# A change to a kernel

A Trainium2 kernel in raw Bass. Each change is traced through the code before it is run; then its result is given, and at the end why.

## The inputs

From the reference program:

~~~python
kernel_name = 'mk_prb_d1_jaxref_r4_0c5936'
_drawn_inputs = setup_inputs
def setup_inputs(seed: int=0):
    np.random.seed(seed)
    _w = jnp.asarray
    def _L0_attn_setup():
        import jax, jax.numpy as jnp
        import numpy as np
        HIDDEN = 512
        KEY = 512
        EPS = 1e-05
        key = jax.random.key(seed)
        k1, k2, k3 = jax.random.split(key, 3)
        B, S = (4, 512)
        x = jax.random.normal(k1, (B, S, HIDDEN), dtype=jnp.float32)
        bq = 1.0 / np.sqrt(HIDDEN)
        qkv = jax.random.uniform(k2, (HIDDEN, KEY * 3), minval=-bq, maxval=bq, dtype=jnp.float32)
        bo = 1.0 / np.sqrt(KEY)
        o_proj = jax.random.uniform(k3, (KEY, HIDDEN), minval=-bo, maxval=bo, dtype=jnp.float32)
        gamma = jnp.ones((HIDDEN,), dtype=jnp.float32)
        beta = jnp.zeros((HIDDEN,), dtype=jnp.float32)
        return {'x': x, 'qkv': qkv, 'o_proj': o_proj, 'gamma': gamma, 'beta': beta}
    _L0_attn_in = _L0_attn_setup()
    def _L0_ffn_setup():
        import jax, jax.numpy as jnp
        import numpy as np
        def _sparsify_2to4(h):
            B, S, I = h.shape
            g = h.reshape(B, S, I // 4, 4)
            a = jnp.abs(g)
            _, idx = jax.lax.top_k(a, 2)
            pos = jnp.arange(4)
            mask = (pos == idx[..., 0:1]) | (pos == idx[..., 1:2])
            return (g * mask.astype(g.dtype)).reshape(B, S, I)
        key = jax.random.key(seed)
        k1, k2, k3, k4 = jax.random.split(key, 4)
        B, S, H, I = (4, 512, 512, 2048)
        x = jax.random.normal(k1, (B, S, H), dtype=jnp.float32)
        w_gate = jax.random.normal(k2, (H, I), dtype=jnp.float32) / np.sqrt(H)
        w_up = jax.random.normal(k3, (H, I), dtype=jnp.float32) / np.sqrt(H)
        w_down = jax.random.normal(k4, (I, H), dtype=jnp.float32) / np.sqrt(I)
        return {'x': x, 'w_gate': w_gate, 'w_up': w_up, 'w_down': w_down}
    _L0_ffn_in = _L0_ffn_setup()
    _d = {'L0_attn_x': _L0_attn_in['x'], 'L0_attn_qkv': _L0_attn_in['qkv'], 'L0_attn_o_proj': _L0_attn_in['o_proj'], 'L0_attn_gamma': _L0_attn_in['gamma'], 'L0_attn_beta': _L0_attn_in['beta'], 'L0_ffn_w_gate': _L0_ffn_in['w_gate'], 'L0_ffn_w_up': _L0_ffn_in['w_up'], 'L0_ffn_w_down': _L0_ffn_in['w_down']}
    _x0 = _d['L0_attn_x']
    _d['L0_attn_x'] = jax.random.normal(jax.random.fold_in(jax.random.key(seed), 1), (1, 2048, 512), dtype=_x0.dtype)
    del _x0
    return _d
def setup_inputs(seed=0):
    import zlib
    import numpy as np
    out = dict(_drawn_inputs(seed))
    spreads = {'L0_attn_gamma': (1.0, 0.6), 'L0_attn_beta': (0.0, 0.526)}
    factors = {'L0_attn_qkv': 3.124, 'L0_attn_o_proj': 2.993}
    for name, (base, spread) in spreads.items():
        noise = np.random.default_rng([zlib.crc32(name.encode()), seed]).standard_normal(out[name].shape)
        drawn = base * np.exp(spread * noise) if base else spread * noise
        out[name] = jnp.asarray(drawn.astype(out[name].dtype))
    for name, factor in factors.items():
        out[name] = (out[name] * factor).astype(out[name].dtype)
    return out
~~~

## The kernel

This version passes the check below. Parts that the changes do not touch are left out, as marked.

~~~python
import concourse.bass as bass
from concourse import mybir
from contextlib import ExitStack
ALU = mybir.AluOpType
ACT = mybir.ActivationFunctionType
AX = mybir.AxisListType
F32 = mybir.dt.float32
F32R = mybir.dt.float32r
BF16 = mybir.dt.bfloat16
P = 128
W = 512
EPS = 1e-5
# ... lines 13 to 15 left out
NOP = 7
def attention_ffn(nc, x, x_t, qkv_t, o_proj, gamma, beta, w_units, w_down, out):
    _, S, D = x.shape
    KT = D // P
    NT = S // P
    NCH = S // W
    TC = W // P
    G = 4
    NJ = w_down.shape[0] // (G * P)
# ... lines 25 to 28 left out
    xt_chunks = x_t.rearrange("(k p) (c w) -> c p k w", p=P, w=W)
# ... lines 30 to 36 left out
    NQ = 2 * NJ
    NWU = NQ * 4
    NDU = NJ * 2
    NU = NWU + NDU
    wop_dram = nc.dram_tensor("w_operands", (NWU, P, 2 * NOP * P), F32, kind="Internal").ap()
    dwop_dram = nc.dram_tensor("down_operands", (NJ, 2, P, 2 * 2 * D), F32, kind="Internal").ap()
    def fills(kind, n):
# ... lines 44 to 96 stand in the diff
            return 12
# ... lines 98 to 117 stand in the diff
        ng = len(key_tiles(i))
        return range(0, min(HEAD, ng)) if kind == "head" else range(HEAD, ng)
    for kind, n, k in steps:
        if kind == "row_turn":
            turn_no[kind, n] = len(turn_no)
        elif kind in ("head", "attend"):
# ... lines 124 to 126 left out
        elif kind == "scores":
            for g in range(len(key_tiles(n))):
                prod_no[kind, n, g] = len(prod_no)
# ... lines 130 to 136 stand in the diff
        KB = 1024
        base = (nc.sbuf_base + 31) // 32 * 32
        def at(name, offset, shape, dt):
            return nc.alloc_sbuf_tensor_at(name, shape, dt, offset=base + offset)
        bank = [ctx.enter_context(nc.psum_tensor(f"bank{b}", [P, W], F32)) for b in range(8)]
        prod_bank, turn_bank, o_bank = bank[0:4], bank[4:7], bank[7]
        row_bank = [bank[6], bank[7], bank[4], bank[5]]
# ... lines 144 to 150 stand in the diff
        mu_hi, mu_lo = at("mu_hi", 128 * KB, [P, KT, W], F32R), at("mu_lo", 136 * KB, [P, KT, W], F32R)
        vo_hi, vo_lo = at("vo_hi", 144 * KB, [P, KT, W], F32R), at("vo_lo", 152 * KB, [P, KT, W], F32R)
        zg_hi, zg_lo = at("zg_hi", 160 * KB, [P, KT, W], F32R), at("zg_lo", 168 * KB, [P, KT, W], F32R)
        raw = at("raw", 176 * KB, [P, 2, G * W], F32)
        rows = at("rows", 192 * KB, [P, 2, W], F32)
        pT_hi, pT_lo = at("pT_hi", 196 * KB, [P, PT_RING, W], F32R), at("pT_lo", 200 * KB, [P, PT_RING, W], F32R)
        first_raw = at("first_raw", 144 * KB, [P, 2, G * W], F32)
        xw = at("xw", 80 * KB, [P, TC, D], F32)
# ... lines 159 to 169 stand in the diff
        beats_a, beats_b = at("beats_a", 56 * KB, [P, 2, W], BF16), at("beats_b", 58 * KB, [P, 2, W], BF16)
        beats_c, pair_sum = at("beats_c", 60 * KB, [P, 2, W], BF16), at("pair_sum", 62 * KB, [P, 2, W], BF16)
# ... lines 172 to 177 stand in the diff
        hs_lo = [at(f"hs_lo{r}", o * KB, [P, W], F32R) for r, o in enumerate((156, 158, 92, 94))]
        last_mag = [at(f"last_mag{i}", o * KB, [P, G, W], F32) for i, o in enumerate((128, 64))]
        last_hi = [at(f"last_hi{i}", (o + 8) * KB, [P, G, W], F32R) for i, o in enumerate((128, 64))]
        last_lo = [[at(f"last_lo{i}_{r}", (o + 16 + 2 * r) * KB, [P, W], F32R) for r in range(G)] for i, o in enumerate((128, 64))]
        hid_a = [at(f"hid_a{i}", (176 + 2 * i) * KB, [P, W], F32) for i in range(6)]
# ... lines 183 to 204 left out
        affine_loaded = sem("affine_loaded")
        xw_loaded, xt_loaded = sem("xw_loaded"), [sem(f"xt_loaded{c}") for c in range(NCH)]
        row_stat_stored, spread_loaded = sem("row_stat_stored"), sem("spread_loaded")
        xn_stored = [sem(f"xn_stored{c}") for c in range(NCH)]
        w_loaded = [[sem(f"{m}_loaded{k}") for k in range(KT)] for m in ("wq", "wk", "wv", "wo")]
        w_hi_ready = [sem(f"{m}_hi_ready") for m in ("wq", "wk", "wv", "wo")]
        w_ready = [sem(f"{m}_ready") for m in ("wq", "wk", "wv", "wo")]
        wv_early_ready = sem("wv_early_ready")
        resid_stored = sem("resid_stored")
        rows_loaded = [sem("rows_loaded0"), sem("rows_loaded1")]
        consts_ready, pool_step = sem("consts_ready"), sem("pool_step")
        stats_ready, rstd_ready, rstd2_ready, scale_ready = sem("stats_ready"), sem("rstd_ready"), sem("rstd2_ready"), sem("scale_ready")
        rows_wide_ready, rows_turned = sem("rows_wide_ready"), sem("rows_turned")
        xn_ready, xh_scaled, xh_affine, xh_hi_ready, xh_ready = (sem(n) for n in ("xn_ready", "xh_scaled", "xh_affine", "xh_hi_ready", "xh_ready"))
        turn_full, turn_hi, turn_free = sem("turn_full"), sem("turn_hi"), sem("turn_free")
# ... lines 220 to 226 stand in the diff
        wset_loaded = [sem("wset0_loaded"), sem("wset1_loaded")]
        dw_loaded, acc_loaded, out_stored = sem("dw_loaded"), sem("acc_loaded"), sem("out_stored")
        full = [sem("gate_full"), sem("up_full")]
        kept = [sem("gate_kept"), sem("up_kept")]
        summed = [sem("gate_summed"), sem("up_summed")]
        silu_ready, hid_ready, mag_ready = sem("silu_ready"), sem("hid_ready"), sem("mag_ready")
        pick_step, picked, hs_hi_ready, hs_ready = sem("pick_step"), sem("picked"), sem("hs_hi_ready"), sem("hs_ready")
        last_hs_ready = sem("last_hs_ready")
        down_full, added = sem("down_full"), sem("added")
        PICK = 11
        X_ORDER = (B11, B21, T2, T3, T1, B22, T4)
        F_P1, F_P2, F_P6, F_P7, F_P5, F_P3, F_P4, FILLS = 1, 2, 3, 4, 5, 6, 7, 7
        N_Q = 2 * NQ
        ND = N_Q
# ... lines 241 to 243 left out
        def pool_splits(m, k):
            return m == 2 and k in (0, KT - 1)
        def split_done(m, k):
            if pool_splits(m, k):
                return wv_early_ready, 1 if k == 0 else 2
# ... lines 249 to 260 stand in the diff
        def b_tile(n, r):
            return hid_b[(2 * n + r) % 8]
        def unit_of(d, r):
# ... lines 264 to 269 stand in the diff
            return hs_hi if i < ND - 2 else last_hi[i - (ND - 2)]
        def hs_lo_at(i):
            return hs_lo if i < ND - 2 else last_lo[i - (ND - 2)]
        def down_bank(i, t):
            return bank[((6, 7, 2, 3), (0, 1, 4, 5), (6, 7, 2, 3))[i - (ND - 3)][t] if i >= ND - 3 else 6 + (TC * i + t) % 2]
# ... lines 275 to 279 left out
        def _(sp):
# ... lines 281 to 283 left out
            sp.dma_start(xw[:], x_chunks[0]).then_inc(xw_loaded, 16)
            sp.dma_start(gamma_t[:], gamma).then_inc(affine_loaded, 16)
            sp.dma_start(beta_t[:], beta).then_inc(affine_loaded, 16)
# ... lines 287 to 316 stand in the diff
                    sp.dma_start(dst[:, 0, :], stage_of(d_hi, u)[:].bitcast(F32).rearrange("p r d -> p (r d)")).then_inc(unit_stored[s], 16)
                    sp.dma_start(dst[:, 1, :], stage_of(d_lo, u)[:].bitcast(F32).rearrange("p r d -> p (r d)")).then_inc(unit_stored[s], 16)
                else:
                    dst = wop_dram[u].rearrange("p (h x) -> p h x", h=2)
                    sp.dma_start(dst[:, 0, :], stage_of(u_hi, u)[:].bitcast(F32).rearrange("p o i -> p (o i)")).then_inc(unit_stored[s], 16)
                    sp.dma_start(dst[:, 1, :], stage_of(u_lo, u)[:].bitcast(F32).rearrange("p o i -> p (o i)")).then_inc(unit_stored[s], 16)
            def load_X(p, o, k0, c):
                sp.dma_start(X_raw[o][:], xn_dram[c, k0:k0 + 2].rearrange("k p w -> p k w")).then_inc(X_loaded[3 if o == T3 else o], 16)
            def load_set(n):
                q = n % NQ
                for m in range(4):
                    sp.dma_start(wset[n % 2][:, m, :, :, :].bitcast(F32).rearrange("p h o i -> p (h o i)"),
# ... lines 329 to 345 stand in the diff
            sp.wait_ge(group_attended, len(group_no))
            load_set(1)
            sp.wait_ge(resid_stored, 16 * NT)
            load_down(0)
            sp.dma_start(acc[:], resid_dram[0:2 * TC].rearrange("t p d -> p t d")).then_inc(acc_loaded, 16)
            for n in range(N_Q + 2):
                d = n - 2
                if n == NQ - 1:
                    for c in (2, 3):
                        sp.wait_ge(xn_stored[c], 32)
                    sp.wait_ge(full[1], FILLS * n + F_P1)
                    load_X(1, B11, 0, 2)
                    sp.wait_ge(full[1], FILLS * n + F_P7)
                    load_X(1, T3, 0, 3)
                    sp.wait_ge(full[1], FILLS * n + F_P3)
                    load_X(1, B22, 2, 3)
                    load_X(1, B21, 2, 2)
                if n + 2 < N_Q:
# ... lines 364 to 370 stand in the diff
                        tile = (down_half[d] % 2) * TC + t
                        sp.wait_ge(added, TC * d + t + 1)
                        sp.dma_start(out_tiles[(d // NQ) * 2 * TC + tile], acc[:, tile, :]).then_inc(out_stored, 16)
                    if d == NQ - 1:
                        sp.wait_ge(out_stored, 16 * 2 * TC)
                        sp.dma_start(acc[:], resid_dram[2 * TC:NT].rearrange("t p d -> p t d")).then_inc(acc_loaded, 16)
            sp.wait_ge(out_stored, 16 * NT)
        @block.gpsimd
        def _(pool):
# ... lines 380 to 387 left out
            done = 3
            def small_step(ins):
# ... lines 390 to 392 left out
                pool.wait_ge(pool_step, done)
            for kind, n, k in steps:
                if kind == "x_rstd":
# ... lines 396 to 403 left out
                    small_step(nc.gpsimd.tensor_scalar(norm_var_eps[:, own], norm_var[:, own], EPS, None, ALU.add))
                    nc.gpsimd.tensor_tensor(rstd2[:, own], norm_var_eps[:, own], neg_half[:], ALU.pow).then_inc(rstd2_ready, 1)
                elif kind == "split" and pool_splits(n, k):
                    pool.wait_ge(w_hi_ready[n], k + 1)
                    nc.gpsimd.tensor_tensor(turned[n][1][:, k, :], w_raw(n, k), turned[n][0][:, k, :].bitcast(F32),
# ... lines 409 to 423 stand in the diff
                            nc.gpsimd.tensor_tensor(stage_of(d_lo, u)[:], stage_of(d_raw, u)[:], stage_of(d_hi, u)[:].bitcast(F32),
                                                    ALU.subtract).then_inc(unit_lo, 1)
                        else:
                            nc.gpsimd.tensor_tensor(stage_of(u_lo, u)[:], stage_of(u_raw, u)[:], stage_of(u_hi, u)[:].bitcast(F32),
# ... lines 428 to 434 left out
        def _(pe):
            def three(dst, pairs, **flags):
                for n, ((l_hi, l_lo), (r_hi, r_lo)) in enumerate(pairs):
                    pe.matmul(dst, l_hi, r_hi, start=(n == 0 and flags.get("first", True)), stop=False)
                    pe.matmul(dst, l_hi, r_lo, start=False, stop=False)
                    last = pe.matmul(dst, l_lo, r_hi, start=False, stop=(n == len(pairs) - 1 and flags.get("last", True)))
                return last
            def bank_of_product(no):
                if no >= PROD_RING:
                    pe.wait_ge(prod_free, no - PROD_RING + 1)
                return prod_bank[no % PROD_RING]
            def cols(t, k, a, b):
                return t[0][:, k, a:b], t[1][:, k, a:b]
            def product(kind, n, k, lhs, a, rhs, width=W):
# ... lines 449 to 459 stand in the diff
            def turn_probs(n, g):
                no = turn_no["probs", n, g]
# ... lines 462 to 467 stand in the diff
            def attend_group(n, g):
                keys, slot = key_tiles(n)[g], group_no[n, g] % PT_RING
                pe.wait_ge(turn_free, turn_no["probs", n, g] + 1)
                three(o_bank[:], [((pT_hi[:, slot, b * P:(b + 1) * P], pT_lo[:, slot, b * P:(b + 1) * P]),
                                   (v_hi[g][:, b, :], v_lo[g][:, b, :])) for b, t in enumerate(keys)],
                      first=(g == 0), last=(g == len(key_tiles(n)) - 1)).then_inc(group_attended, 1)
            pe.wait_ge(consts_ready, 2)
            for kind, n, k in steps:
                if kind in ("qk_weight", "vo_weight"):
# ... lines 477 to 481 left out
                    for q in range(KT):
# ... lines 483 to 485 left out
                        for m in together:
                            last = three(dst[m][:], [(cols(turned[left], q, m * P, (m + 1) * P), cols(turned[right], q, 0, W))],
                                         first=(q == 0), last=(q == KT - 1))
# ... lines 489 to 492 left out
                elif kind == "x_turn":
                    for i, row in enumerate((2, 3, 0, 1)):
                        pe.wait_ge(rows_wide_ready, i + 1)
                        for t in range(TC):
                            last = pe.transpose(row_bank[row][:, t * P:(t + 1) * P], rows_wide[:, row, t, :], ident[:])
                        last.then_inc(rows_turned, 1)
                elif kind == "z" and n == 0 and k < 2:
# ... lines 500 to 503 left out
                    for q in range(KT):
                        pe.wait_ge(xh_ready, q + 1)
                        for m in (0, 1):
                            last = three(dst[m][:], [(cols((mu_hi, mu_lo), q, m * P, (m + 1) * P), cols((xT_hi[n], xT_lo[n]), q, 0, W))],
                                         first=(q == 0), last=(q == KT - 1))
                            if q == KT - 1:
                                last.then_inc(prod_full, 1)
                elif kind == "z":
                    pe.wait_ge(prod_free, prod_no["qk_weight", 0, KT - 1] + 1)
                    pe.wait_ge(xh_ready, KT * (n + 1))
                    product(kind, n, k, (mu_hi, mu_lo), k * P, (xT_hi[n], xT_lo[n]))
                elif kind == "v":
                    pe.wait_ge(prod_free, prod_no["vo_weight", 0, KT - 1] + 1)
                    pe.wait_ge(xh_ready, KT * (n + 1))
                    product(kind, n, k, (xT_hi[n], xT_lo[n]), k * P, (vo_hi, vo_lo))
                elif kind == "scores":
                    pe.wait_ge(prod_free, prod_no["z", n // TC, KT - 1] + 1)
# ... lines 521 to 523 left out
                    pe.wait_ge(exp_ready, n + 1)
                    for g in groups_of(kind, n):
                        turn_probs(n, g)
# ... lines 527 to 532 stand in the diff
                            turn_probs(n, g + HEAD)
                        attend_group(n, g)
            pe.wait_ge(prod_free, len(prod_no))
            pe.wait_ge(turn_free, len(turn_no))
            def block_product(m, n, w_op, x_op, dst, first):
                for kt in range(2):
# ... lines 539 to 542 left out
                    last = pe.matmul(dst[:], u[:, 1, :], x_hi, start=False, stop=(kt == 1), skip_group_check=True)
                last.then_inc(full[m], 1)
            def gate_up(n):
                X, Y, Z = bank[0:2], bank[2:4], bank[4:6]
                new_X = n % NQ == 0
                def X_wait(i):
                    if new_X:
                        pe.wait_ge(X_ready, NOP * (n // NQ) + i + 1)
# ... lines 551 to 584 left out
            def bank_free(i, t):
                no, last = TC * i + t, N_Q - 1
# ... lines 587 to 591 left out
                elif i == ND - 2:
                    if t == 0:
                        pe.wait_ge(silu_ready, 4 * last + 3)
                    elif t == 1:
                        pe.wait_ge(hid_ready, 4 * last + 3)
                    else:
                        pe.wait_ge(summed[t - 2], 3 * last + 3)
                else:
                    pe.wait_ge(added, TC * (ND - 3) + t + 1)
            def down(i):
                if i % 2 == 0:
                    pe.wait_ge(dw_loaded, 32 * (i // 2 + 1))
                for t in range(TC):
                    bank_free(i, t)
                    dst = down_bank(i, t)[:]
                    for r in range(G):
                        if t == 0 and i < ND - 2:
                            pe.wait_ge(hs_ready, G * i + r + 1)
# ... lines 610 to 616 stand in the diff
                    last.then_inc(down_full, 1)
            for n in range(N_Q + 2):
                if n < N_Q:
                    gate_up(n)
                if n == 1:
                    pe.wait_ge(rows_ready, NT)
# ... lines 623 to 625 left out
        def _(act):
# ... lines 627 to 631 left out
            def probs_hi(n, g):
                no, gno = turn_no["probs", n, g], group_no[n, g]
# ... lines 634 to 644 left out
            def X_halves(p):
                for i, o in enumerate(X_ORDER):
# ... lines 647 to 650 left out
                    if p:
                        act.wait_ge(full[1], FILLS * (NQ - 1) + i + 1)
# ... lines 653 to 655 left out
            for kind, n, k in steps:
# ... lines 657 to 659 left out
                elif kind == "xh":
                    if (n, k) == (0, 0):
                        act.wait_ge(affine_loaded, 32)
                    act.wait_ge(xh_scaled, 2 * n + k // 2 + 1)
                    affines += 1
# ... lines 665 to 672 stand in the diff
                    dst = {"qk_weight": mu_hi, "vo_weight": vo_hi, "z": zg_hi, "v": v_hi[n]}[kind]
                    act.wait_ge(prod_full, no + 1)
                    if (kind, n, k) == ("v", 2, 0):
                        act.wait_ge(xn_stored[n], 32)
# ... lines 677 to 686 stand in the diff
                        nc.scalar.copy(stage_of(u_hi, u)[:], stage_of(u_raw, u)[:]).then_inc(unit_hi, 1)
                elif kind == "xw_load":
                    act.wait_ge(stats_ready, n)
                    act.dma_start(xw[:], x_chunks[n]).then_inc(xw_loaded, 16)
                elif kind == "row_store":
                    act.wait_ge(turn_free, turn_no["row_turn", n] + 1)
                    act.dma_start(row_stats_dram[n].rearrange("v t p -> (v t) p"), rows_turned_t[0:4 * TC, :]).then_inc(row_stat_stored, 16)
                elif kind == "row_spread":
                    act.wait_ge(row_stat_stored, 16 * n)
# ... lines 696 to 703 stand in the diff
                    for h in range(2):
                        act.dma_start(xt_raw[n][h][:], xt_chunks[n][:, 2 * h:2 * h + 2, :]).then_inc(xt_loaded[n], 16)
                elif kind == "xn_store":
                    for h in range(2):
                        act.wait_ge(xn_ready, 2 * n + h + 1)
                        act.dma_start(xn_dram[n, 2 * h:2 * h + 2].rearrange("k p w -> p k w"), xt_raw[n][h][:]).then_inc(xn_stored[n], 16)
# ... lines 710 to 794 left out
        def _(dve):
            made = [0]
            def step(ins):
                made[0] += 1
                ins.then_inc(vec_step, 1)
                return made[0]
            def probs_lo(n, g):
                no = turn_no["probs", n, g]
# ... lines 803 to 806 left out
            def row_over(c, row):
                src = row_bank[row][:].rearrange("p (o w) -> p o w", o=1) if c == 0 else spread[c][:, row:row + 1, :]
                return src.broadcast_to((P, 2, W))
# ... lines 810 to 833 left out
            for kind, n, k in steps:
# ... lines 835 to 844 left out
                elif kind == "x_stats":
                    dve.wait_ge(vec_step, stats_made)
                    for t in range(TC):
                        last = nc.vector.bn_aggr(mean_var[:, n * TC + t, :], stats[:, t, :])
                    last.then_inc(stats_ready, 1)
                elif kind == "x_scale":
# ... lines 851 to 853 left out
                    done = step(nc.vector.scalar_tensor_tensor(out=shift, in0=mean_var[:, own, 0], scalar=-1.0, in1=rstd,
# ... lines 855 to 859 left out
                    dve.wait_ge(vec_step, done)
                    nc.vector.tensor_tensor(row_stat[:, n, 3, :, 0], shift, rstd2[:, own], ALU.mult).then_inc(scale_ready, 1)
                elif kind == "x_rows":
                    dve.wait_ge(scale_ready, 1)
                    for row in (2, 3, 0, 1):
                        nc.vector.tensor_scalar(rows_wide[:, row, :, :], row_stat[:, 0, row, :, :].broadcast_to((P, TC, P)), 1.0, None,
                                                ALU.mult).then_inc(rows_wide_ready, 1)
                elif kind == "xh_pre":
                    dve.wait_ge(xt_loaded[n], 32)
                    if n:
# ... lines 870 to 880 stand in the diff
                    t = xt_raw[n][k]
                    done = step(nc.vector.tensor_tensor(t[:], t[:], row_over(n, 0), ALU.mult))
                    dve.wait_ge(vec_step, done)
                    nc.vector.tensor_tensor(t[:], t[:], row_over(n, 1), ALU.add).then_inc(xn_ready, 1)
                elif kind == "row_turn":
                    no = turn_no[kind, n]
                    dve.wait_ge(turn_full, no + 1)
                    if n >= 2:
                        dve.wait_ge(row_stat_stored, 16 * (n - 1))
                    nc.vector.tensor_copy(rows_turned_t[0:4 * TC, :], turn_bank[no % TURN_RING][0:4 * TC, 0:P]).then_inc(turn_free, 1)
                elif kind == "xh":
                    dve.wait_ge(xh_hi_ready, KT * n + k + 1)
                    nc.vector.tensor_tensor(xT_lo[n][:, k, :], xh_raw[n][:, k, :], xT_hi[n][:, k, :].bitcast(F32),
                                            ALU.subtract).then_inc(xh_ready, 1)
                elif kind in ("qk_weight", "vo_weight", "z", "v"):
                    no = prod_no[kind, n, k]
# ... lines 897 to 899 left out
                    if (kind, n, k) == ("v", NCH - 1, 0):
                        dve.wait_ge(xn_stored[n], 32)
                    nc.vector.tensor_tensor(dst_lo[:, k, :], prod_bank[no % PROD_RING][:], dst_hi[:, k, :].bitcast(F32),
                                            ALU.subtract).then_inc(prod_free, 1)
                elif kind == "scores":
                    groups, slot, parts = key_tiles(n), n % 2, 0
# ... lines 906 to 912 stand in the diff
                        dve.wait_ge(prod_full, no + 1)
                        full_w = len(keys) * P - (P if g == len(groups) - 1 else 0)
                        if full_w:
                            last = nc.vector.tensor_scalar(raw[:, slot, g * W:g * W + full_w], src[:, 0:full_w], 1.0, None, ALU.mult,
                                                           ALU.max, accum_out=part_max[:, slot, parts:parts + 1])
                            parts += 1
                            if g < len(groups) - 1:
                                last.then_inc(prod_free, 1)
                    diagonal = raw[:, slot, n * P:(n + 1) * P]
                    nc.vector.tensor_tensor(diagonal, src[:, full_w:full_w + P], causal[:], ALU.add).then_inc(prod_free, 1)
                    dve.wait_ge(prod_free, prod_no[kind, n, len(groups) - 1] + 1)
                    done = step(nc.vector.reduce_max(part_max[:, slot, parts:parts + 1], diagonal, AX.X))
                    dve.wait_ge(vec_step, done)
                    done = step(nc.vector.reduce_max(row_max[:, slot:slot + 1], part_max[:, slot, 0:parts + 1], AX.X))
                    dve.wait_ge(vec_step, done)
                    nc.vector.tensor_scalar(neg_max[:, slot:slot + 1], row_max[:, slot:slot + 1], -SCALE, None,
                                            ALU.mult).then_inc(max_ready, 1)
# ... lines 930 to 962 left out
            def add_down(i, t):
                no, d = TC * i + t, down_half[i]
# ... lines 965 to 1082 left out
def kernel(**inputs):
# ... lines 1084 to 1104 left out
    for name in INPUTS:
        a = np.ascontiguousarray(laid[name])
        arrays[name] = a
        args.append(nc.dram_tensor(name, a.shape, mybir.dt.from_np(a.dtype), kind="ExternalInput").ap())
# ... lines 1109 to 1112 left out
~~~

## The check

Each version is built for the chip and then run in the instruction-level simulator with its race detector on. The run must end, and the outputs must be finite and agree with the reference within bounds. A version can fail by a data race, a semaphore race, a deadlock, NaN or inf, wrong values, a read of memory that it has not written, or a refusal by the build. The simulator fills memory that was never written with NaN and refuses most reads of bytes that still belong to an earlier tile.

## Change 1, to the kernel above

~~~diff
--- before.py
+++ after.py
@@ -44,53 +44,61 @@
         return [(kind, n, k) for k in range(KT)]
     qk, vo = fills("qk_weight", 0), fills("vo_weight", 0)
     xh, z, v = ([fills(kind, c) for c in range(NCH)] for kind in ("xh", "z", "v"))
-    x_stats, x_rstd, x_scale, xh_pre, row_turn, xw_load, row_store, row_spread, xt_load, xn_store = (
-        [(kind, c, 0) for c in range(NCH)] for kind in ("x_stats", "x_rstd", "x_scale", "xh_pre", "row_turn", "xw_load", "row_store",
+    x_stats, x_rstd, x_scale, row_turn, xw_load, row_store, row_spread, xt_load, xn_store = (
+        [(kind, c, 0) for c in range(NCH)] for kind in ("x_stats", "x_rstd", "x_scale", "row_turn", "xw_load", "row_store",
                                                         "row_spread", "xt_load", "xn_store"))
-    stat, xn = [fills("stat", c) for c in range(NCH)], [fills("xn", c)[0:2] for c in range(NCH)]
+    stat = [fills("stat", c) for c in range(NCH)]
+    xh_pre, xn = ([fills(kind, c)[0:2] for c in range(NCH)] for kind in ("xh_pre", "xn"))
     exp = [("exp", n, 0) for n in range(NT)]
     split = [fills("split", m) for m in range(4)]
     steps = [step for k in range(KT) for step in (split[0][k], split[1][k])]
     steps += [*stat[0], x_stats[0], qk[0], qk[1], split[2][0], split[3][0], x_rstd[0], qk[2], split[2][1], split[3][1], qk[3],
               xw_load[1], split[2][2], split[3][2], split[2][3], split[3][3], x_scale[0], ("x_rows", 0, 0), vo[0], vo[1], ("x_turn", 0, 0),
-              xh_pre[0], vo[2], xh[0][0], stat[1][0], xh[0][1], stat[1][1], vo[3], xh[0][2], stat[1][2], xh[0][3], stat[1][3],
-              x_stats[1], x_rstd[1], *z[0][0:2], xn[0][0], xw_load[2], x_scale[1], xn[0][1], z[0][2], z[0][3], row_turn[1], row_store[1],
-              ("PACE", 0, 0)]
-    steps += [*stat[2], x_stats[2], x_rstd[2], v[0][0], ("scores", 0, 0), exp[0], row_spread[1], v[0][1], xw_load[3],
-              v[0][2], xn_store[0]]
+              *xh_pre[0], vo[2], xh[0][0], stat[1][0], xh[0][1], stat[1][1], vo[3], xh[0][2], stat[1][2], xh[0][3], stat[1][3],
+              x_stats[1], x_rstd[1], *z[0][0:2], xn[0][0], xw_load[2], x_scale[1], z[0][2], z[0][3], row_turn[1], row_store[1], xn[0][1]]
+    steps += [v[0][0], ("scores", 0, 0), row_spread[1], exp[0], *stat[2], x_stats[2], x_rstd[2], v[0][1], xw_load[3], v[0][2], xn_store[0],
+              ("RUN", 0, 0)]
     before = {7: [z[2][0], *z[2][1:4]]}
-    between = {3: [*z[1][0:3], z[1][3], v[1][1]],
-               11: [*z[3], *v[3]]}
-    beside = {0: [v[0][3], exp[1], x_scale[2], xh_pre[1], *xh[1][0:2]],
-              1: [exp[2], *xh[1][2:4], v[1][0], row_turn[2], row_store[2]],
-              2: [exp[3], *stat[3], x_stats[3], x_rstd[3]],
-              3: [v[1][2], exp[4], *xn[1], xt_load[2], x_scale[3], row_turn[3], xn_store[1], row_spread[2], row_store[3]],
-              4: [v[1][3], exp[5], xh_pre[2], *xh[2][0:2]],
-              5: [exp[6], *xh[2][2:4]],
-              6: [exp[7], *xn[2]],
-              7: [exp[8], xn_store[2], ("PACE", 1, 0)],
-              8: [v[2][0], row_spread[3], xt_load[3], v[2][1]],
-              9: [v[2][2], xh_pre[3], *xh[3][0:2]],
-              10: [v[2][3], *xh[3][2:4], *xn[3], xn_store[3]]}
+    between = {3: [*z[1], *v[1][0:2]],
+               7: [("RUN", 0, 1), ("RUN", 1, 0)],
+               11: [*z[3], *v[3], ("RUN", 2, 0)]}
+    beside = {0: [xh_pre[1][0], exp[1], v[0][3], xh_pre[1][1]],
+              1: [exp[2], *xh[1]],
+              2: [exp[3], x_scale[2], row_turn[2], row_store[2]],
+              3: [v[1][2], exp[4], *stat[3], x_stats[3], x_rstd[3], *xn[1], xt_load[2], xn_store[1], row_spread[2]],
+              4: [v[1][3], exp[5], *xh_pre[2]],
+              5: [exp[6], *xh[2], x_scale[3], row_turn[3], row_store[3]],
+              6: [exp[7]],
+              7: [exp[8], *xn[2]],
+              8: [v[2][0], xn_store[2], v[2][1], ("RUN", 1, 1)],
+              9: [row_spread[3], xt_load[3], v[2][2], *xh_pre[3]],
+              10: [v[2][3], *xh[3], *xn[3], xn_store[3]],
+              NT - 2: [("RUN", 2, 1)]}
     for i in range(NT):
         steps += [*before.get(i, []), ("head", i, 0)]
         if i >= 1:
             steps.append(("rows_store", i - 1, 0))
         steps += between.get(i, [])
-        if i == TC * (NCH - 1) - 1:
-            steps.append(("PACE", 2, 0))
         if i + 1 < NT:
             steps.append(("scores", i + 1, 0))
             if ("exp", i + 1, 0) not in beside.get(i, []) and i < 8:
                 steps.append(("exp", i + 1, 0))
-        if i == NT - 2:
-            steps.append(("PACE", 3, 0))
         steps += [*beside.get(i, []), ("attend", i, 0)]
         if i + 1 < NT:
             steps.append(("rows_load", i + 1, 0))
     def key_tiles(i):
         return [range(g, min(g + TC, i + 1)) for g in range(0, i + 1, TC)]
-    RUNS = ((0, 24), (24, NU))
+    last_chunk = [(24, 28), (56, 60), (88, 92), (120, 124)]
+    RUNS = ((0, 20, 2, [*last_chunk, (180, 188)]), (20, 26, 1, last_chunk), (26, NU, 1, [(128, 132), (136, 140), (144, 148), (152, 156)]))
+    RINGS = 5
+    run_of, slot_of, use_of, uses = {}, {}, {}, [0] * RINGS
+    uses_after = []
+    for r, (first, last, _, places) in enumerate(RUNS):
+        for u in range(first, last):
+            run_of[u], slot_of[u] = r, (u - first) % len(places)
+            use_of[u] = uses[slot_of[u]]
+            uses[slot_of[u]] += 1
+        uses_after.append(list(uses))
     def passes(step):
         kind, n, _ = step
         if kind in ("qk_weight", "vo_weight", "z", "v"):
@@ -98,20 +106,20 @@
         if kind in ("scores", "attend"):
             return 3 * (n + 1)
         return 0
-    def paced(a, b, run):
-        first, last = run
-        total, count = sum(passes(step) for step in steps[a:b]), last + 2 - first
+    def paced(some, r):
+        first, last, lag, _ = RUNS[r]
+        total, count = sum(passes(step) for step in some), last + lag + 1 - first
         placed, gone, done = [], 0, 0
-        for step in steps[a:b]:
+        for step in some:
             placed.append(step)
             gone += passes(step)
             while done < count and done * total < gone * count:
-                placed.append(("unit", first + done, run is RUNS[1]))
+                placed.append(("unit", first + done, r))
                 done += 1
         return placed
-    marks = [steps.index(("PACE", i, 0)) for i in range(4)]
-    steps = [*steps[:marks[0]], *paced(marks[0] + 1, marks[1], RUNS[0]), *steps[marks[1] + 1:marks[2]],
-             *paced(marks[2] + 1, marks[3], RUNS[1]), *steps[marks[3] + 1:]]
+    for r in range(len(RUNS)):
+        a, b = steps.index(("RUN", r, 0)), steps.index(("RUN", r, 1))
+        steps = [*steps[:a], *paced(steps[a + 1:b], r), *steps[b + 1:]]
     HEAD = 2
     turn_no, prod_no, split_no, group_no = {}, {}, {}, {}
     def groups_of(kind, i):
@@ -130,7 +138,7 @@
         elif kind in ("qk_weight", "vo_weight", "z", "v"):
             prod_no[kind, n, k] = len(prod_no)
             split_no[kind, n, k] = len(split_no)
-    PROD_RING, TURN_RING, PT_RING, STAGES = 4, 3, 2, 4
+    PROD_RING, TURN_RING, PT_RING = 4, 3, 2
     with ExitStack() as ctx:
         def sem(name):
             return ctx.enter_context(nc.semaphore(name))
@@ -144,7 +152,7 @@
         xT_hi = [at(f"xT_hi{c}", 8 * c * KB, [P, KT, W], F32R) for c in range(NCH)]
         xT_lo = [at(f"xT_lo{c}", (32 + 8 * c) * KB, [P, KT, W], F32R) for c in range(NCH)]
         xt_raw = [[at(f"xt_raw{c}_{h}", o * KB, [P, 2, W], F32) for h, o in enumerate(pair)]
-                  for c, pair in enumerate(((8, 12), (180, 188), (80, 84), (120, 124)))]
+                  for c, pair in enumerate(((8, 12), (16, 20), (80, 84), (120, 124)))]
         xh_raw = [at(f"xh_raw{c}", (32 + 8 * c) * KB, [P, KT, W], F32) for c in range(NCH)]
         v_hi = [at(f"v_hi{c}", (64 + 8 * c) * KB, [P, TC, D], F32R) for c in range(NCH)]
         v_lo = [at(f"v_lo{c}", (96 + 8 * c) * KB, [P, TC, D], F32R) for c in range(NCH)]
@@ -159,11 +167,10 @@
         rows_wide = at("rows_wide", 88 * KB, [P, 4, TC, P], F32)
         spread = [None, at("spread", 112 * KB, [P, 4, W], F32), None, at("spread_last", 88 * KB, [P, 4, W], F32)]
         spread[2] = spread[1]
-        def stages(name, inside, shape, dt):
-            return [[at(f"{name}{run}{s}", (o + inside) * KB, shape, dt) for s, o in enumerate(places)]
-                    for run, places in enumerate(((24, 56, 88, 120), (128, 136, 144, 152)))]
-        u_hi, u_lo, u_raw = stages("u_hi", 0, [P, NOP, P], F32R), stages("u_lo", 4, [P, NOP, P], F32R), stages("u_raw", 4, [P, NOP, P], F32)
-        d_hi, d_lo, d_raw = stages("d_hi", 0, [P, 2, D], F32R), stages("d_lo", 4, [P, 2, D], F32R), stages("d_raw", 4, [P, 2, D], F32)
+        def stages(name, part, shape, dt):
+            return [[at(f"{name}{r}_{i}", place[part] * KB, shape, dt) for i, place in enumerate(run[3])] for r, run in enumerate(RUNS)]
+        u_hi, u_lo, u_raw = stages("u_hi", 0, [P, NOP, P], F32R), stages("u_lo", 1, [P, NOP, P], F32R), stages("u_raw", 1, [P, NOP, P], F32)
+        d_hi, d_lo, d_raw = stages("d_hi", 0, [P, 2, D], F32R), stages("d_lo", 1, [P, 2, D], F32R), stages("d_raw", 1, [P, 2, D], F32)
         X_hi = [at(f"X_hi{o}", 8 * o * KB, [P, 2, W], F32R) for o in range(NOP)]
         X_lo = [at(f"X_lo{o}", (8 * o + 4) * KB, [P, 2, W], F32R) for o in range(NOP)]
         X_raw = [at(f"X_raw{o}", (8 * o + 4) * KB, [P, 2, W], F32) for o in range(NOP)]
@@ -172,6 +179,7 @@
         wset = [at("wset0", 128 * KB, [P, 4, 2, NOP, P], F32R), at("wset1", 64 * KB, [P, 4, 2, NOP, P], F32R)]
         acc = at("acc", 96 * KB, [P, 2 * TC, D], F32)
         dw = at("dw", 112 * KB, [P, 2, 2, 2, D], F32R)
+        dw_last = at("dw_last", 0, [P, 2, 2, 2, D], F32R)
         g_sum = [at(f"g_sum{i}", (160 + 2 * i) * KB, [P, W], F32) for i in range(4)]
         mag = at("mag", 168 * KB, [P, G, W], F32)
         hs_hi = at("hs_hi", 168 * KB, [P, G, W], F32R)
@@ -220,7 +228,7 @@
         prod_full, prod_hi, prod_free = sem("prod_full"), sem("prod_hi"), sem("prod_free")
         vec_step = sem("vec_step")
         max_ready, exp_ready, group_attended, rows_ready = sem("max_ready"), sem("exp_ready"), sem("group_attended"), sem("rows_ready")
-        unit_loaded, unit_stored = [sem(f"unit_loaded{s}") for s in range(STAGES)], [sem(f"unit_stored{s}") for s in range(STAGES)]
+        unit_loaded, unit_stored = [sem(f"unit_loaded{s}") for s in range(RINGS)], [sem(f"unit_stored{s}") for s in range(RINGS)]
         unit_step, unit_summed, unit_hi, unit_lo = sem("unit_step"), sem("unit_summed"), sem("unit_hi"), sem("unit_lo")
         X_loaded = [sem(f"X_loaded{o}") for o in (0, 1, 2)] + [sem("X_loaded_b12")]
         X_summed, X_hi_ready, X_ready = sem("X_summed"), sem("X_hi_ready"), sem("X_ready")
@@ -249,12 +257,10 @@
             return w_ready[m], k if m == 2 else k + 1
         def is_down(u):
             return u >= NWU
-        def run_of(u):
-            return RUNS[1] if u >= RUNS[1][0] else RUNS[0]
-        def in_run(u, run):
-            return RUNS[run][0] <= u < RUNS[run][1]
+        def in_run(u, r):
+            return RUNS[r][0] <= u < RUNS[r][1]
         def stage_of(buffers, u):
-            return buffers[0 if u < RUNS[0][1] else 1][u % STAGES]
+            return buffers[run_of[u]][slot_of[u]]
         last_turn = {i: turn_no["probs", i, len(key_tiles(i)) - 1] + 1 for i in range(NT)}
         def a_tile(n, r):
             return hid_a[(2 * n + r) % 6]
@@ -264,6 +270,8 @@
             n = 2 * (d // 2) + r // 2
             return a_tile(n, r % 2) if d % 2 == 0 else b_tile(n, r % 2)
         down_half = [*range(ND - 2), ND - 1, ND - 2]
+        def dw_at(j):
+            return dw if j < ND // 2 - 1 else dw_last
         def mag_at(i):
             return mag if i < ND - 2 else last_mag[i - (ND - 2)]
         def hs_hi_at(i):
@@ -287,30 +295,27 @@
             for k in range(KT):
                 sp.dma_start(w_raw(2, k), qkv_tiles[2, k]).then_inc(w_loaded[2][k], 16)
                 sp.dma_start(w_raw(3, k), o_proj_tiles[k]).then_inc(w_loaded[3][k], 16)
-            for c in (0, 1):
-                if c == 1:
-                    sp.wait_ge(w_ready[0], KT)
-                    sp.wait_ge(w_ready[1], KT)
-                for h in range(2):
-                    sp.dma_start(xt_raw[c][h][:], xt_chunks[c][:, 2 * h:2 * h + 2, :]).then_inc(xt_loaded[c], 16)
+            for h in range(2):
+                sp.dma_start(xt_raw[0][h][:], xt_chunks[0][:, 2 * h:2 * h + 2, :]).then_inc(xt_loaded[0], 16)
             for n in range(2):
                 sp.dma_start(rows[:, n, :], x_tiles[n]).then_inc(rows_loaded[n], 16)
+            sp.wait_ge(prod_full, prod_no["qk_weight", 0, KT - 1] + 1)
+            for h in range(2):
+                sp.dma_start(xt_raw[1][h][:], xt_chunks[1][:, 2 * h:2 * h + 2, :]).then_inc(xt_loaded[1], 16)
+            sp.wait_ge(rows_turned, 4)
             def load_unit(u):
-                s = u % STAGES
-                if u == 0:
-                    sp.wait_ge(prod_full, prod_no["qk_weight", 0, KT - 1] + 1)
-                    sp.wait_ge(rows_turned, 4)
-                if u == RUNS[1][0]:
+                s = slot_of[u]
+                if u == RUNS[2][0]:
                     sp.wait_ge(prod_full, prod_no["z", NCH - 1, KT - 1] + 1)
                     sp.wait_ge(prod_full, prod_no["v", NCH - 1, KT - 1] + 1)
-                if u >= STAGES:
-                    sp.wait_ge(unit_stored[s], 32 * (u // STAGES))
+                if use_of[u]:
+                    sp.wait_ge(unit_stored[s], 32 * use_of[u])
                 if is_down(u):
                     sp.dma_start(stage_of(d_raw, u)[:], down_units[(u - NWU) // 2, (u - NWU) % 2]).then_inc(unit_loaded[s], 16)
                 else:
                     sp.dma_start(stage_of(u_raw, u)[:, 0:4, :], w_units[u]).then_inc(unit_loaded[s], 16)
             def store_unit(u):
-                s = u % STAGES
+                s = slot_of[u]
                 sp.wait_ge(unit_lo, u + 1)
                 if is_down(u):
                     dst = dwop_dram[(u - NWU) // 2, (u - NWU) % 2].rearrange("p (h x) -> p h x", h=2)
@@ -329,17 +334,18 @@
                                  wop_dram[4 * q + m]).then_inc(wset_loaded[n % 2], 16)
             def load_down(j):
                 for h in range(2):
-                    sp.dma_start(dw[:, h, :, :, :].bitcast(F32).rearrange("p s r d -> p (s r d)"), dwop_dram[j % NJ, h]).then_inc(dw_loaded, 16)
+                    sp.dma_start(dw_at(j)[:, h, :, :, :].bitcast(F32).rearrange("p s r d -> p (s r d)"), dwop_dram[j % NJ, h]).then_inc(dw_loaded, 16)
             for kind, n, k in steps:
                 if kind == "unit":
-                    if n == RUNS[k][0]:
+                    first, last, lag, _ = RUNS[k]
+                    if n == first:
                         load_unit(n)
-                    if in_run(n - 2, k):
-                        store_unit(n - 2)
+                    if in_run(n - lag - 1, k):
+                        store_unit(n - lag - 1)
                     if in_run(n + 1, k):
                         load_unit(n + 1)
-            for s in range(STAGES):
-                sp.wait_ge(unit_stored[s], 32 * ((NU - 1 - s) // STAGES + 1))
+            for s in range(RINGS):
+                sp.wait_ge(unit_stored[s], 32 * uses[s])
             load_set(0)
             sp.wait_ge(rows_ready, NT)
             sp.dma_start(resid_dram[NT - 1], rows[:, (NT - 1) % 2, :]).then_inc(resid_stored, 16)
@@ -364,7 +370,10 @@
                     sp.wait_ge(full[1], FILLS * (n + 1))
                     load_set(n + 2)
                 if d >= 0 and d % 2 == 1 and d + 1 < ND:
-                    sp.wait_ge(down_full, TC * (d + 1))
+                    if d + 1 == ND - 2:
+                        sp.wait_ge(full[1], FILLS * (N_Q - 1) + F_P2)
+                    else:
+                        sp.wait_ge(down_full, TC * (d + 1))
                     load_down((d + 1) // 2)
                 if d >= 0 and d % NQ >= NQ - 2:
                     for t in range(TC):
@@ -409,15 +418,15 @@
                                             ALU.subtract).then_inc(wv_early_ready, 1)
                 elif kind == "unit":
                     if in_run(n, k) and not is_down(n):
-                        s, t = n % STAGES, stage_of(u_raw, n)
-                        pool.wait_ge(unit_loaded[s], 16 * (n // STAGES + 1))
+                        t = stage_of(u_raw, n)
+                        pool.wait_ge(unit_loaded[slot_of[n]], 16 * (use_of[n] + 1))
                         nc.gpsimd.tensor_tensor(t[:, S1, :], t[:, S3, :], t[:, A22, :], ALU.add).then_inc(unit_step, 1)
                         pool.wait_ge(unit_step, 3 * n + 1)
                         nc.gpsimd.tensor_tensor(t[:, S2, :], t[:, S1, :], t[:, A11, :], ALU.subtract).then_inc(unit_step, 1)
                         nc.gpsimd.tensor_tensor(t[:, S3, :], t[:, A11, :], t[:, S3, :], ALU.subtract).then_inc(unit_step, 1)
                         pool.wait_ge(unit_step, 3 * n + 3)
                         nc.gpsimd.tensor_tensor(t[:, S4, :], t[:, A12, :], t[:, S2, :], ALU.subtract).then_inc(unit_summed, 1)
-                    u = n - 1
+                    u = n - RUNS[k][2]
                     if in_run(u, k):
                         pool.wait_ge(unit_hi, u + 1)
                         if is_down(u):
@@ -449,11 +458,16 @@
                 no = prod_no[kind, n, k]
                 three(bank_of_product(no)[:, 0:width], [(cols(lhs, q, a, a + P), cols(rhs, q, 0, width)) for q in range(KT)]
                       ).then_inc(prod_full, 1)
+            def row_bank_free(no):
+                if no < TURN_RING - 1:
+                    pe.wait_ge(xh_scaled, 2)
+                elif no == TURN_RING - 1:
+                    pe.wait_ge(xn_ready, 2)
             def turn_rows(n):
                 no = turn_no["row_turn", n]
                 if no >= TURN_RING:
                     pe.wait_ge(turn_free, no - TURN_RING + 1)
-                pe.wait_ge(xn_ready, 2)
+                row_bank_free(no)
                 pe.wait_ge(scale_ready, n + 1)
                 pe.transpose(turn_bank[no % TURN_RING][0:4 * TC, 0:P], row_stat[:, n, :, :, :].rearrange("p v t o -> p (v t o)"),
                              ident[:]).then_inc(turn_full, 1)
@@ -462,6 +476,7 @@
                 dst_bank = turn_bank[no % TURN_RING]
                 if no >= TURN_RING:
                     pe.wait_ge(turn_free, no - TURN_RING + 1)
+                row_bank_free(no)
                 for b, t in enumerate(key_tiles(n)[g]):
                     last = pe.transpose(dst_bank[:, b * P:(b + 1) * P], raw[:, n % 2, t * P:(t + 1) * P], ident[:])
                 last.then_inc(turn_full, 1)
@@ -527,6 +542,8 @@
                 elif kind == "attend":
                     if n >= 1:
                         pe.wait_ge(rows_ready, n)
+                    else:
+                        pe.wait_ge(xn_ready, 2)
                     pe.wait_ge(prod_free, prod_no["v", n // TC, n % TC] + 1)
                     for g in range(len(key_tiles(n))):
                         if g + HEAD < len(key_tiles(n)):
@@ -610,7 +627,7 @@
                         elif t == 0:
                             pe.wait_ge(last_hs_ready, G * (i - (ND - 2)) + r + 1)
                         s_hi, s_lo = hs_hi_at(i)[:, r, t * P:(t + 1) * P], hs_lo_at(i)[r][:, t * P:(t + 1) * P]
-                        d_h, d_l = dw[:, r // 2, 0, r % 2, :], dw[:, r // 2, 1, r % 2, :]
+                        d_h, d_l = dw_at(i // 2)[:, r // 2, 0, r % 2, :], dw_at(i // 2)[:, r // 2, 1, r % 2, :]
                         pe.matmul(dst, s_hi, d_h, start=(r == 0), stop=False)
                         pe.matmul(dst, s_hi, d_l, start=False, stop=False)
                         last = pe.matmul(dst, s_lo, d_h, start=False, stop=(r == G - 1))
@@ -665,8 +682,8 @@
                     h = xh_raw[n][:, k, :]
                     nc.scalar.activation(h, h, ACT.Identity, bias=beta_t[:, k:k + 1], scale=gamma_t[:, k:k + 1]).then_inc(xh_affine, 1)
                     act.wait_ge(xh_affine, affines)
-                    if (n, k) == (1, 0):
-                        act.wait_ge(xn_stored[0], 32)
+                    if n in (1, 2) and k == 0:
+                        act.wait_ge(xn_stored[n - 1], 32)
                     nc.scalar.copy(xT_hi[n][:, k, :], h).then_inc(xh_hi_ready, 1)
                 elif kind in ("qk_weight", "vo_weight", "z", "v"):
                     no = prod_no[kind, n, k]
@@ -677,10 +694,10 @@
                     if (kind, n, k) == ("v", NCH - 1, 0):
                         act.wait_ge(xn_ready, 2 * NCH)
                     nc.scalar.copy(dst[:, k, :], prod_bank[no % PROD_RING][:]).then_inc(prod_hi, 1)
-                elif kind == "unit" and in_run(n - 1, k):
-                    u = n - 1
+                elif kind == "unit" and in_run(n - RUNS[k][2], k):
+                    u = n - RUNS[k][2]
                     if is_down(u):
-                        act.wait_ge(unit_loaded[u % STAGES], 16 * (u // STAGES + 1))
+                        act.wait_ge(unit_loaded[slot_of[u]], 16 * (use_of[u] + 1))
                         nc.scalar.copy(stage_of(d_hi, u)[:], stage_of(d_raw, u)[:]).then_inc(unit_hi, 1)
                     else:
                         act.wait_ge(unit_summed, u + 1)
@@ -696,8 +713,8 @@
                     if n == 2:
                         act.wait_ge(xn_ready, 2 * n)
                     if n == NCH - 1:
-                        for s in range(STAGES):
-                            act.wait_ge(unit_stored[s], 32 * ((RUNS[0][1] - 1 - s) // STAGES + 1))
+                        for s in range(RINGS):
+                            act.wait_ge(unit_stored[s], 32 * uses_after[1][s])
                     act.dma_start(spread[n][:], row_stats_dram[n].rearrange("v t p -> v (t p)").partition_broadcast(P)).then_inc(spread_loaded, 16)
                 elif kind == "xt_load":
                     act.wait_ge(stats_ready, NCH)
@@ -870,11 +887,10 @@
                         dve.wait_ge(spread_loaded, 16 * n)
                     else:
                         dve.wait_ge(rows_turned, 2)
-                    for h in range(2):
-                        part = xh_raw[n][:, 2 * h:2 * h + 2, :]
-                        done = step(nc.vector.tensor_tensor(part, xt_raw[n][h][:], row_over(n, 2), ALU.mult))
-                        dve.wait_ge(vec_step, done)
-                        nc.vector.tensor_tensor(part, part, row_over(n, 3), ALU.add).then_inc(xh_scaled, 1)
+                    part = xh_raw[n][:, 2 * k:2 * k + 2, :]
+                    done = step(nc.vector.tensor_tensor(part, xt_raw[n][k][:], row_over(n, 2), ALU.mult))
+                    dve.wait_ge(vec_step, done)
+                    nc.vector.tensor_tensor(part, part, row_over(n, 3), ALU.add).then_inc(xh_scaled, 1)
                 elif kind == "xn":
                     if n == 0:
                         dve.wait_ge(rows_turned, 4)
@@ -906,7 +922,7 @@
                     if n >= 2:
                         dve.wait_ge(exp_ready, n - 1)
                     if n == 2 * TC:
-                        dve.wait_ge(xn_stored[1], 32)
+                        dve.wait_ge(unit_stored[4], 32 * uses_after[0][4])
                     for g, keys in enumerate(groups):
                         no = prod_no[kind, n, g]
                         src = prod_bank[no % PROD_RING]
~~~

### Trace

1. Hunks in order.
   - Step tables: `xh_pre` becomes two steps per chunk; `PACE` marks become `RUN` marks; `between` and `beside` are reordered.
   - `RUNS` has three runs with a lag and places; `RINGS = 5`; `run_of`, `slot_of`, `use_of` and `uses_after` are new.
   - `paced` takes a run index.
   - `STAGES` goes. `xt_raw[1]` moves from 180/188 to 16/20 KB. Stages are built from `RUNS`. `dw_last` is at 0 KB.
   - Semaphores `unit_loaded` and `unit_stored` become five each.
   - SP: new waits before the `xt_raw[1]` load and in `load_unit`/`store_unit`; `dw_at`; an earlier `load_down` for the last pair.
   - Pool and ACT: unit work is delayed by the lag.
   - PE: `row_bank_free`, and a wait in attend 0.
   - ACT: the `xn_stored` wait covers n = 1 and 2, and `row_spread[3]` waits `uses_after[1]`.
   - DVE: `xh_pre` per half; scores 8 waits `unit_stored[4]`.

2. Ring counts. NJ = 4, so NQ = 8, NWU = 32, NDU = 8 and NU = 40. Run 0 has units 0..19 on five slots, so uses are [4,4,4,4,4]. Run 1 has 20..25 on slots 0,1,2,3,0,1, giving [6,6,5,5,4]. Run 2 has 26..39, giving [10,10,8,8,4]. The final SP waits `32 * uses[s]` match the number of stores.

3. Can a load wait for a store issued later on SP? In run 0, `load_unit(u)` is issued at step u-1, and its old unit u-5 is stored at step (u-5)+3 = u-2. In run 1 the ring is 4 and the lag 1: unit u-4 is stored at step u-2. Both stores are earlier. Step count is `last + lag + 1 - first` = 23 for run 0, so n reaches 22 and stores unit 19. Run 1 goes to n = 27 and stores 25; run 2 goes to 41 and stores 39. Nothing is left over.

4. Unit hand-offs at n = 2: Pool sums unit 2, then waits `unit_hi >= 1`. ACT at the same step copies unit 0 after `unit_summed >= 1`, which Pool made at n = 0. Down units are 32..39, all last, so `unit_step` 3n+1 stays in count.

5. Slot 4 lies in `raw`: 180–184 and 188–192 KB. Row tile n fills 512(n+1) bytes of its 8 KiB slot. Tile 6 ends at 179.5 and tile 7 at 188, so neither touches it. Tile 8 reaches 180.5, and `dve.wait_ge(unit_stored[4], 32 * uses_after[0][4])` = 128 precedes its first write. All run 0 unit steps sit before `("RUN", 0, 1)` in `between[7]`, ahead of scores 8, so the wait can be met by earlier steps.

6. `xt_raw[1]` at 16..24 KB lies in `xT_hi[2]`. ACT writes that at xh[2] after the new `act.wait_ge(xn_stored[n - 1], 32)` for n = 2, and `xn_store[1]` is in `beside[3]`, before xh[2] in `beside[5]`. This order is sound. The earlier owner of those bytes is in left-out lines; the load does wait for the last qk product.

7. The same question for every `xn_stored` wait: is the store ahead of the wait on the queue that issues it? `xn_store` is an ACT step: `act.dma_start(xn_dram[n, 2 * h:2 * h + 2]...).then_inc(xn_stored[n], 16)`, two halves, 32 in all.
   - n = 0: `xn_store[0]` comes before `("RUN", 0, 0)`; xh[1] is in `beside[1]`. Good order.
   - n = 2: the kept ACT lines are `if (kind, n, k) == ("v", 2, 0): act.wait_ge(xn_stored[n], 32)`. The old tables put `xn_store[2]` in `beside[7]` and v[2][0] in `beside[8]`. The new row is `8: [v[2][0], xn_store[2], v[2][1], ("RUN", 1, 1)]`. The store now follows the v step.

8. Does `paced` swap them? Run 1 covers this stretch, but `placed.append(step)` keeps the order and only inserts unit steps. ACT walks `for kind, n, k in steps` in sequence. At ("v", 2, 0) it first waits `prod_full`, then waits for `xn_stored[2]` to reach 32, while the only printed increments of that semaphore are the two DMAs that ACT would issue at its next listed step. The value remains 0. SP's uses of `xn_stored` are waits, for chunks 2 and 3.

9. Could the wait be avoided or satisfied otherwise? `v = fills("v", c)` gives exactly ("v", 2, 0) for v[2][0], and the diff leaves the two ACT lines as context above its changed hunk. The reason for the wait is real: v_hi[2] occupies 80–88 KB, and `xt_raw[2]` (80, 84) is the source of that store. Nothing printed opens it.

10. What stops behind it: ACT never does `prod_hi` for that product. DVE's lo subtraction for v[2][0] needs the hi part, so `prod_free` stops; PE then stalls. Run 1's remaining units stop too, since `unit_hi` is ACT's. SP waits in `store_unit` on `unit_lo`.

11. Remaining places, briefly. Row banks: `row_bank = [bank[6], bank[7], bank[4], bank[5]]`; turn numbers 0 and 1 (banks 4, 5, rows 2 and 3) need `xh_scaled >= 2`; number 2 (bank 6) and bank 7 in attend 0 need `xn_ready >= 2`. The waits fit the readers. The `dw_last` tile covers 0–16 KB, X_hi/X_lo 0 and 1; SP waits `full[1]` at the last n up to `F_P2`. The products' operand order is in left-out lines, and this lies long after the stall.

12. Weighing: the `beside[8]` order makes ACT wait for its own later DMA on every schedule. No earlier fault was found in the printed lines. The forecast is a hang at ("v", 2, 0), with ACT waiting on `xn_stored[2]`.

Verdict before the run: it deadlocks (chance of passing: 3 in 100).

### Result

The version deadlocked.

~~~text
DeadlockException: Deadlock detected!
simulate(): machine quiescent with 22 timeline(s) still parked — deadlock:
  core 0 I-2047: parked on SemWait { wait: SyncWait { sync_type: semaphore, id: 158, ant_name: Some("prod_free"), wait_mode: sem_ge_imm, wait_value: Some(47), wait_reg: None }, receive_overhead_ns: 12 }
  core 0 I-414: parked on SemWait { wait: SyncWait { sync_type: semaphore, id: 156, ant_name: Some("prod_full"), wait_mode: sem_ge_imm, wait_value: Some(60), wait_reg: None }, receive_overhead_ns: 0 }
  core 0 I-5764: parked on SemWait { wait: SyncWait { sync_type: semaphore, id: 110, ant_name: Some("xn_stored2"), wait_mode: sem_ge_imm, wait_value: Some(32), wait_reg: None }, receive_overhead_ns: 8 }
  core 0 I-7100: parked on SemWait { wait: SyncWait { sync_type: semaphore, id: 157, ant_name: Some("prod_hi"), wait_mode: sem_ge_imm, wait_value: Some(29), wait_reg: None }, receive_overhead_ns: 7 }
  core 0 I-938: parked on SemWait { wait: SyncWait { sync_type: semaphore, id: 164, ant_name: Some("unit_loaded0"), wait_mode: sem_ge_imm, wait_value: Some(112), wait_reg: None }, receive_overhead_ns: 35 }
[cut]
~~~

## Trying a fix

Steps 7 and 8 found it. I-5764 is parked on `xn_stored2` at 32, at ACT's v[2][0]; `prod_hi` 29 is DVE's lo half of that product, and `prod_free` 47 gates PE's attend 8. The store must precede v[2][0]; the wait protects `xt_raw[2]`. The message is cut.

~~~diff
--- before.py
+++ after.py
@@ -71,5 +71,5 @@
               6: [exp[7]],
               7: [exp[8], *xn[2]],
-              8: [v[2][0], xn_store[2], v[2][1], ("RUN", 1, 1)],
+              8: [xn_store[2], v[2][0], v[2][1], ("RUN", 1, 1)],
               9: [row_spread[3], xt_load[3], v[2][2], *xh_pre[3]],
               10: [v[2][3], *xh[3], *xn[3], xn_store[3]],
~~~

ACT now issues both DMAs of `xn_store[2]` before it waits for 32. Their own waits, `xn_ready` 5 and 6, are met by xn[2] in `beside[7]`, ahead on DVE. The step has no passes, so the unit counts stay. The other `xn_stored` waits have their stores ahead. Chunk 3, run 2 and the early `dw_last` load have not yet run to the end; a race there, resting on left-out lines, is the remaining risk. Chance of passing: 84 in 100.

The patched version passed the check.

The run confirms that the swapped row ends the deadlock, and that chunk 3, run 2 and the `dw_last` load finish within the check (the patched version was not run on a chip). The patch cures the fault: both DMAs are issued before the wait, which stays. It adds no wait and gives up only the changed order of `xn_store[2]` and `v[2][0]`. The other `xn_stored` waits need no mending.

## Why change 1 failed

The rule, from the code: a wait must not precede its only increments in one engine's stream. The Trainium skill's hang guide lists unsatisfiable semaphore waits as a cause, so a chip would hang too (not run). Before the change the row order protected these lines: `xn_store[2]` stood in `beside[7]`, ahead of `v[2][0]` in `beside[8]`.

The trace in hindsight. The forecast was right, and steps 7 and 8 decided it.

Step 10 is false in its tail. It says "Run 1's remaining units stop too" and "SP waits in `store_unit` on `unit_lo`". The parked `unit_loaded0` value 112 is 16 × 7, and the seventh use of slot 0 is unit 26, the first of run 2. Pool had thus passed run 1. The `prod_full` value of 60 is the count after the last product of `z[3]`: 36 split products and 24 score groups. SP waits for it before it loads unit 26, so SP likely stands there. The rest of step 10 agrees with the message.

Step 1 is loose on one point: it lists new waits in `load_unit`/`store_unit`. `store_unit` gains no wait, `load_unit` counts its slot wait anew, and the two waits for unit 0 moved out of it. Nothing in the forecast rests on this.

Step 6 left the earlier owner of 16 to 24 KB to unseen lines. The patched version keeps that placement and passed.

Step 9 calls the two ACT lines context in the diff. They stand between two hunks, in the kernel listing only; they are unchanged, so its point holds.

To carry over. When steps in a shared schedule table are reordered, check for each engine that every semaphore wait still comes after the DMAs and other instructions that the same engine must issue to satisfy it.
